# A change to a kernel

A Trainium2 kernel in raw Bass for eight cores. Each change is traced through the code before it is run; then its result is given, and at the end why.

## The inputs

From the reference program:

~~~python
kernel_name = 'mk_recurrent_d1_jaxref_1024_8783a4'
~~~

The reference program's inputs, by name, type and shape, before any split over the cores:

~~~text
L0_attn_x: float32 [8, 4096, 1024]
L0_attn_decay_logit: float32 [1024]
L0_attn_W: float32 [1024, 1024]
L0_attn_b: float32 [1024]
L0_attn_conv_w: float32 [1024, 1, 5]
L0_attn_conv_b: float32 [1024]
L0_ffn_cn_w1: float32 [1024, 1024]
L0_ffn_cn_b1: float32 [1024]
L0_ffn_cn_w2: float32 [1024, 512]
L0_ffn_cn_b2: float32 [512]
L0_ffn_cn_w3: float32 [512, 256]
L0_ffn_cn_b3: float32 [256]
L0_ffn_cn_w4: float32 [256, 1]
L0_ffn_cn_b4: float32 [1]
L0_ffn_gc_w1: float32 [1024, 512]
L0_ffn_gc_b1: float32 [512]
L0_ffn_gc_w2: float32 [512, 256]
L0_ffn_gc_b2: float32 [256]
L0_ffn_gc_w3: float32 [256, 1]
L0_ffn_gc_b3: float32 [1]
L0_ffn_adaptive_range: float32 [1]
~~~

## The kernel

This version passes the check below. Parts that the changes do not touch are left out, as marked.

~~~python
import numpy as np
from contextlib import ExitStack
import concourse.bass as bass
import concourse.mybir as mybir
from concourse.bass_utils import run_bass_kernel_spmd
F32 = mybir.dt.float32
BF16 = mybir.dt.bfloat16
AF = mybir.ActivationFunctionType
ALU = mybir.AluOpType
AX = mybir.AxisListType
P = 128
D = 1024
NCH = D // P
T = 4096
TT = 256
NT = T // TT
NB = T // P
EPS = 1e-5
N_CORES = 8
GROUPS = [(0,), (1,), (2, 3), (4, 5), (6, 7), (8, 9), (10, 11), (12, 13), (14,), (15,)]
def group_of(i):
    return [i in g for g in GROUPS].index(True)
SV_DL = 0
SV_BATT = 8
SV_CONVB = 16
SV_B1 = 24
SV_B2 = 32
SV_B3 = 36
SV_GB1 = 38
SV_GB2 = 42
SV_CW = 44
SV_W4 = 84
SV_G3 = 86
SV = 88
def build_nc():
    nc = bass.Bass("TRN2", target_bir_lowering=False)
    xt = nc.dram_tensor("x_t", [NT, P, NCH * TT], F32, kind="ExternalInput").ap()
    xr_h = nc.dram_tensor("x_n", [NT, P, 2 * D], F32, kind="ExternalInput").ap()
    wts_h = nc.dram_tensor("w_ret_t", [4, P, 2 * D], F32, kind="ExternalInput").ap()
    w1_h = nc.dram_tensor("cn_w1", [P, NCH, D], F32, kind="ExternalInput").ap()
    w2_h = nc.dram_tensor("cn_w2", [P, NCH, 512], F32, kind="ExternalInput").ap()
    w3_h = nc.dram_tensor("cn_w3", [P, 4, 256], F32, kind="ExternalInput").ap()
    g1_h = nc.dram_tensor("gc_w1", [P, NCH, 512], F32, kind="ExternalInput").ap()
    g2_h = nc.dram_tensor("gc_w2", [P, 4, 256], F32, kind="ExternalInput").ap()
    sv_h = nc.dram_tensor("svec", [P, SV], F32, kind="ExternalInput").ap()
    sr_h = nc.dram_tensor("srow", [1, 4], F32, kind="ExternalInput").ap()
    yt = nc.dram_tensor("y_t", [NT, P, NCH * TT], F32, kind="ExternalOutput").ap()
    scr = nc.dram_tensor("scr_stats", [NB * 2 * P], F32, kind="Internal").ap()
    uses = [0] * 8
    slot = {}
    held = [None] * 8
    def place(key, bank):
        slot[key] = (bank, uses[bank], held[bank])
        uses[bank] += 1
        held[bank] = key
# ... lines 56 to 101 left out
    with ExitStack() as ctx:
        e_ = ctx.enter_context
        def sb(name, shape, dt):
            return e_(nc.sbuf_tensor(name, shape, dt))
        def sem(name):
            return e_(nc.semaphore(name))
        wtsb = sb("wtsb", [P, NCH, D], BF16)
        w1b = sb("w1b", [P, NCH, D], BF16)
        wy = sb("wy", [P, 4, D], BF16)
        w2b = sb("w2b", [P, NCH, 512], BF16)
        w3b = sb("w3b", [P, 4, 256], BF16)
        w4b = sb("w4b", [P, 2, P], BF16)
        gw2b = sb("gw2b", [P, 4, 256], BF16)
        gw3b = sb("gw3b", [P, 2, P], BF16)
        diag = sb("diag", [P, 40, P], BF16)
        svec = sb("svec_s", [P, SV], F32)
        srb = sb("srb", [P, 4], F32)
        a_t = sb("a_t", [P, NCH], F32)
        a_s = sb("a_s", [P, NCH], F32)
        oma = sb("oma", [P, NCH], F32)
        bsum = sb("bsum", [P, NCH], F32)
# ... lines 123 to 126 left out
        carry = sb("carry", [P, NCH], F32)
        ones_f = sb("ones_f", [P, P], F32)
        sel = sb("sel", [P, 4], F32)
        gcvb = sb("gcvb", [P, NCH], BF16)
        gch1b = sb("gch1b", [P, 4], BF16)
        gch2b = sb("gch2b", [P, 2], BF16)
        bnst = sb("bnst", [P, 4, 2, 6], F32)
        sd = sb("sd", [P, NB], F32)
        stat = sb("stat", [P, NT, 2, 2], F32)
        mrT = [sb(f"mrT{i}", [P, 32], F32) for i in range(2)]
        rm = sb("rm", [P, NB], F32)
        rmsum = sb("rmsum", [P, 1], F32)
        MR = sb("MR", [P, 512], F32)
        xn = [sb(f"xn{i}", [P, NCH * TT], F32) for i in range(3)]
        xnb = [sb(f"xnb{i}", [P, NCH, TT + 4], BF16) for i in range(2)]
        scanb = sb("scanb", [P, NCH, TT], F32)
        svb = sb("svb", [P, NCH, TT], BF16)
        Us = sb("Us", [P, NCH, TT], F32)
        Vs = sb("Vs", [P, NCH, TT], F32)
        h1 = [sb(f"h1_{i}", [P, NCH, TT], BF16) for i in range(2)]
        h2 = [sb(f"h2_{i}", [P, 4, TT], BF16) for i in range(2)]
        h3 = [sb(f"h3_{i}", [P, 2, TT], BF16) for i in range(2)]
        pre = sb("pre", [P, 4, 2, TT], F32)
        tk = [sb(f"tk{i}", [P, TT], F32) for i in range(3)]
        kt = [sb(f"kt{i}", [P, TT], F32) for i in range(2)]
        al2 = sb("al2", [P, TT], F32)
        be2 = sb("be2", [P, TT], F32)
        al3, be3 = kt
        sv_ = [sb(f"sret{i}", [P, NCH * TT], F32) for i in range(2)]
        Zb = sb("Zb", [P, NCH * TT], F32)
        xsum = sb("xsum", [P, 4, TT], BF16)
        xr = [sb(f"xr{i}", [P, NCH * TT], F32) for i in range(2)]
        pb = [e_(nc.psum_tensor(f"pb{i}", [P, 512], F32)) for i in range(8)]
        gw1b = sv_[1][:].bitcast(BF16).rearrange("p (c m) -> p c m", c=NCH)
        vs_flat = Vs[:].rearrange("p c t -> p (c t)")
        ring = [xr[0], xr[1], Zb, vs_flat, xn[2]]
        z_sb = scanb[:, 0, :]
        spread = scanb[:].rearrange("p c t -> p (c t)")
        ident = Us[:, 0, 0:P]
        def ct(t):
            return t[:].rearrange("p (c t) -> p c t", c=NCH)
        def bl(t):
            return t[:, :].rearrange("p (b f) -> p b f", b=2)
        def by_tile(t):
            return t[:].rearrange("p (t b) -> p t b", b=2)
        s_small = sem("s_small")
        s_w1 = sem("s_w1")
        s_w2 = sem("s_w2")
        s_w3 = sem("s_w3")
        s_g1 = sem("s_g1")
        s_g2 = sem("s_g2")
# ... lines 178 to 187 left out
        s_full = [sem(f"s_full{i}") for i in range(8)]
        s_at = sem("s_at")
        s_set = sem("s_set")
        s_diag = sem("s_diag")
# ... lines 192 to 194 left out
        s_id = sem("s_id")
# ... lines 196 to 203 left out
        s_gd = sem("s_gd")
        s_ga = sem("s_ga")
        s_ln1 = sem("s_ln1")
        s_xn = sem("s_xn")
        s_cast = sem("s_cast")
        s_halo = sem("s_halo")
        s_scan = sem("s_scan")
        s_car = sem("s_car")
        s_sv = sem("s_sv")
        s_xs = sem("s_xs")
        s_sh = sem("s_sh")
        s_snap = sem("s_snap")
        s_ku = sem("s_ku")
# ... lines 217 to 224 left out
        s_ev = sem("s_ev")
# ... lines 226 to 230 left out
        block = e_(nc.Block())
        def emptied(key):
            if key == "gz":
                return s_gd, 2
# ... lines 235 to 251 left out
        def _(sync):
            sync.dma_start(out=svec[:], in_=sv_h).then_inc(s_small, 16)
            sync.dma_start(out=srb[:], in_=sr_h.broadcast_to([P, 4])).then_inc(s_small, 16)
            def ring_load(i):
                if i >= 5:
                    sync.wait_ge(s_z, i - 4)
                sync.dma_start(out=ring[i % 5][:, :], in_=xr_h[i]).then_inc(s_rl[i % 5], 16)
            def x_load(k):
                sync.dma_start(out=xn[k % 3][:], in_=xt[k]).then_inc(s_x[k % 3], 16)
            def w_load(i):
                if i >= 2:
                    sync.wait_ge(s_wc, i - 1)
                sync.dma_start(out=sv_[i % 2][:], in_=wts_h[i]).then_inc(s_wst[i % 2], 16)
            def mr_load(k):
                if k >= 3:
                    sync.wait_ge(s_xn, k)
                sync.wait_ge(s_scr, 128)
                sync.dma_start(
                    out=MR[:], in_=scr[k * 512:(k + 1) * 512].partition_broadcast(P)).then_inc(s_mr, 16)
            def mean_spread(k):
                sync.wait_ge(s_mr, 16 * (k - 1))
                sync.dma_start(out=ct(xn[k % 3]), in_=MR[:, 0:TT].unsqueeze(1).broadcast_to([P, NCH, TT])
                               ).then_inc(s_nm[k % 3], 16)
            ring_load(0)
            x_load(0)
            ring_load(1)
            ring_load(2)
            x_load(1)
            ring_load(3)
            ring_load(4)
# ... lines 282 to 285 left out
            w_load(2)
            ring_load(10)
            ring_load(11)
            w_load(3)
            for i in range(12, NT):
                ring_load(i)
            for h in range(2):
                sync.wait_ge(s_mrT, h + 1)
                dst = scr[h * 4096:(h + 1) * 4096].rearrange("(j i q) -> i j q", i=4, q=32)
                for i in range(4):
                    sync.dma_start(out=dst[i], in_=mrT[h][32 * i:32 * i + 32, :]).then_inc(s_scr, 16)
            mr_load(2)
            for k in range(NT):
                if k + 2 < NT:
                    if k == 0:
                        sync.wait_ge(s_z, 15)
                    else:
                        sync.wait_ge(s_out3, k)
                    mean_spread(k + 2)
                if k + 3 < NT:
                    mr_load(k + 3)
                if k == NT - 1:
                    sync.wait_ge(s_out3, NT - 2)
                    sync.dma_start(out=xn[(NT - 3) % 3][:], in_=xt[NT - 1]).then_inc(s_xl, 16)
                if k >= 1:
                    sync.wait_ge(s_xa[(k - 1) % 2], 16 * ((k - 1) // 2 + 1))
                    sync.dma_start(out=yt[k - 1], in_=xr[(k - 1) % 2][:]).then_inc(s_out[(k - 1) % 2], 16)
            for h in range(2):
                sync.wait_ge(s_fin, NT + h)
                sync.dma_start(
                    out=yt[NT - 1].rearrange("p (g h f) -> p g h f", g=2, h=2)[:, :, h, :],
                    in_=xr[(NT - 1) % 2][:].rearrange("p (g h f) -> p g h f", g=2, h=2)[:, :, h, :]
                ).then_inc(s_out[(NT - 1) % 2], 16)
            sync.wait_ge(s_out[0], 16 * (NT // 2))
            sync.wait_ge(s_out[1], 16 * (NT // 2 + 1))
        @block.gpsimd
        def _(pool):
            pool.dma_start(out=w1b[:], in_=w1_h).then_inc(s_w1, 16)
            pool.memset(ident, 1.0).then_inc(s_id, 1)
            pool.wait_ge(s_id, 1)
            pool.affine_select(out=ident, in_=ident, pattern=[[1, P]], compare_op=ALU.is_equal, fill=0.0,
                               base=0, channel_multiplier=-1).then_inc(s_id, 1)
            pool.wait_ge(s_small, 32)
            for i in range(40):
                d = pool.affine_select(
                    out=diag[:, i, :],
                    in_=svec[:, SV_CW + i:SV_CW + i + 1].broadcast_to([P, P]),
                    pattern=[[1, P]], compare_op=ALU.is_equal, fill=0.0,
                    base=0, channel_multiplier=-1)
            d.then_inc(s_diag, 1)
            def halo(k):
                if k + 1 < NT:
                    pool.wait_ge(s_xn, k + 2)
                    pool.tensor_copy(out=xnb[k % 2][:, :, TT + 2:TT + 4], in_=ct(xn[(k + 1) % 3])[:, :, 0:2])
                    if k >= 1:
                        pool.wait_ge(s_ev, 4 * k)
                    pool.tensor_copy(out=xnb[(k + 1) % 2][:, :, 0:2],
                                     in_=ct(xn[k % 3])[:, :, TT - 2:TT]).then_inc(s_halo, 1)
                else:
                    pool.wait_ge(s_ev, 4 * (k - 1))
                    pool.memset(xnb[k % 2][:, :, TT + 2:TT + 4], 0.0).then_inc(s_halo, 1)
            def add_x(k):
                pool.wait_ge(s_nm[k % 3], 16 * ((k - 2) // 3 + 1))
                pool.dma_start(out=xn[k % 3][:], in_=xt[k], accum_op=ALU.add).then_inc(s_xc[k % 3], 16)
            def add_residual(k):
                pool.wait_ge(s_fin, k + 1)
                pool.dma_start(out=xr[k % 2][:], in_=xt[k], accum_op=ALU.add).then_inc(s_xa[k % 2], 16)
            pool.memset(xnb[0][:, :, 0:2], 0.0)
            pool.wait_ge(s_r, 2)
            pool.dma_start(out=w2b[:], in_=w2_h).then_inc(s_w2, 16)
            pool.dma_start(out=w3b[:], in_=w3_h).then_inc(s_w3, 16)
            halo(0)
            pool.wait_ge(s_r, 4)
            pool.dma_start(out=gw2b[:], in_=g2_h).then_inc(s_g2, 16)
            pool.wait_ge(s_wc, 4)
            pool.dma_start(out=gw1b, in_=g1_h).then_inc(s_g1, 16)
            for k in range(NT):
                if k + 2 < NT:
                    add_x(k + 2)
                if k + 1 < NT:
                    halo(k + 1)
                if k >= 1:
                    add_residual(k - 1)
        @block.scalar
        def _(act):
            act.wait_ge(s_small, 32)
            act.activation(out=a_t[:], in_=svec[:, SV_DL:SV_DL + 8], func=AF.Tanh, scale=0.5).then_inc(s_at, 1)
            def filled(key):
                b, before, _ = slot[key]
                act.wait_ge(s_full[b], before + 1)
                return pb[b]
            def root(g):
                a, b = 2 * GROUPS[g][0], 2 * GROUPS[g][-1] + 2
                act.wait_ge(s_ve, g + 1)
                act.activation(out=sd[:, a:b], in_=sd[:, a:b], func=AF.Sqrt).then_inc(s_sq, 1)
            def cast_x(k):
                act.wait_ge(s_xn, k + 1)
                act.activation(out=xnb[k % 2][:, :, 2:TT + 2], in_=ct(xn[k % 3]), func=AF.Copy).then_inc(s_cast, 1)
            def cast_scan(k):
                act.wait_ge(s_scan, k + 1)
                act.activation(out=svb[:], in_=scanb[:], func=AF.Copy).then_inc(s_sv, 1)
            def gelu_u(k, j):
                bank = filled(("u", k, j))
                for m in (0, 1):
                    act.activation(out=h1[1][:, 2 * j + m, :], in_=bank[:, m * TT:(m + 1) * TT], func=AF.Gelu,
                                   bias=svec[:, SV_B1 + 2 * j + m:SV_B1 + 2 * j + m + 1]).then_inc(s_h1[0], 1)
            def snap(k, j):
                act.wait_ge(s_sh, 4 * k + j + 1)
                if k >= 1:
                    act.wait_ge(s_vr, 4 * (k - 1) + j + 1)
                act.activation(out=pb[slot[("v", k, j)][0]][:], in_=pb[slot[("u", k, j)][0]][:],
                               func=AF.Copy).then_inc(s_snap, 1)
            def keep_u(k, j):
                bank = filled(("u", k, j))
                if k >= 1:
                    act.wait_ge(s_pm, 8 * (k - 1) + 4 + j + 1)
                act.activation(out=Us[:, 2 * j:2 * j + 2, :], in_=bank[:].rearrange("p (c t) -> p c t", c=2),
                               func=AF.Copy).then_inc(s_ku, 1)
            def gelu_pre(k, c, j):
                n = 8 * k + 4 * (c - 1) + j
                act.wait_ge(s_pre, n + 1)
                for m in (0, 1):
                    act.activation(out=h1[0][:, 2 * j + m, :], in_=pre[:, n % 4, m, :], func=AF.Gelu,
                                   bias=svec[:, SV_B1 + 2 * j + m:SV_B1 + 2 * j + m + 1]).then_inc(s_h1[c], 1)
            def gelu2(k, c, d):
                bank = filled(("l2", k, c, d))
                for m in (0, 1):
                    e = 2 * d + m
                    act.activation(out=h2[c == 0][:, e, :], in_=bank[:, m * TT:(m + 1) * TT], func=AF.Gelu,
                                   bias=svec[:, SV_B2 + e:SV_B2 + e + 1]).then_inc(s_h2[c], 1)
            def gelu3(k, c):
                bank = filled(("l3", k, c))
                for m in (0, 1):
                    act.activation(out=h3[c == 0][:, m, :], in_=bank[:, m * TT:(m + 1) * TT], func=AF.Gelu,
                                   bias=svec[:, SV_B3 + m:SV_B3 + m + 1]).then_inc(s_h3[c], 1)
            def tanh_k(k, c):
                bank = filled(("l4", k, c))
                act.activation(out=tk[c][:], in_=bank[:, 0:TT], func=AF.Tanh, scale=0.5,
                               bias=half_b[:, 0:1]).then_inc(s_tk[c], 1)
            def evict(k, d):
                bank = filled(("a", k, d))
                if d == 0 and k >= 2:
                    act.wait_ge(s_fin, k - 1)
                for m in (0, 1):
                    e = 2 * d + m
                    a = act.activation(out=ct(sv_[k % 2])[:, e, :], in_=bank[:, m * TT:(m + 1) * TT],
                                       func=AF.Identity, bias=bsum[:, e:e + 1])
                a.then_inc(s_ev, 1)
            def tanh_out(k):
                act.wait_ge(s_out3, k + 1)
                act.activation(out=Zb[:], in_=Zb[:], func=AF.Silu).then_inc(s_tg, 1)
# ... lines 437 to 481 left out
            for k in range(NT):
# ... lines 483 to 497 left out
                if k + 1 < NT:
                    for j in range(4):
                        snap(k + 1, j)
                    gelu_pre(k, 2, 0)
                    gelu_u(k + 1, 0)
                    keep_u(k + 1, 0)
                    gelu_pre(k, 2, 1)
                    for j in range(1, 4):
                        gelu_u(k + 1, j)
                    keep_u(k + 1, 1)
                    gelu_pre(k, 2, 2)
                    gelu_pre(k, 2, 3)
                    gelu2(k + 1, 0, 0)
                    keep_u(k + 1, 2)
                    keep_u(k + 1, 3)
                    gelu2(k + 1, 0, 1)
                    cast_scan(k + 1)
                    gelu3(k + 1, 0)
                    gelu2(k, 2, 0)
                    tanh_k(k + 1, 0)
                else:
                    for j in range(4):
                        gelu_pre(k, 2, j)
                    gelu2(k, 2, 0)
                gelu2(k, 2, 1)
# ... lines 523 to 529 left out
        def _(dve):
# ... lines 531 to 544 left out
            def settle(inst):
                inst.then_inc(s_kd, 1)
                n_kd[0] += 1
                dve.wait_ge(s_kd, n_kd[0])
            def stats(g):
                for i in GROUPS[g]:
                    dve.wait_ge(s_rl[i % 5], 16 * (i // 5 + 1))
                    for b in range(2):
                        for h in range(2):
                            n = dve.bn_stats(out=bnst[:, 2 * (i % 2) + b, h, :],
                                             in_=bl(ring[i % 5])[:, b, h * 512:(h + 1) * 512])
                n.then_inc(s_bn, 1)
                dve.wait_ge(s_bn, g + 1)
                for i in GROUPS[g]:
                    for b in range(2):
                        n = dve.bn_aggr(out=stat[:, i, :, b], in_=bnst[:, 2 * (i % 2) + b, :, :])
                n.then_inc(s_ag, 1)
                dve.wait_ge(s_ag, g + 1)
                a, b = GROUPS[g][0], GROUPS[g][-1] + 1
                dve.tensor_scalar(out=by_tile(sd)[:, a:b, :], in0=stat[:, a:b, 1, :], scalar1=float(EPS),
                                  scalar2=None, op0=ALU.add).then_inc(s_ve, 1)
            def inverse(g):
                a, b = GROUPS[g][0], GROUPS[g][-1] + 1
                dve.wait_ge(s_sq, g + 1)
                dve.reciprocal(out=stat[:, a:b, 1, :], in_=by_tile(sd)[:, a:b, :]).then_inc(s_r, 1)
            def turn(h):
                dve.wait_ge(s_r, group_of(8 * h + 7) + 1)
                settle(dve.tensor_scalar(out=stat[:, 8 * h:8 * h + 8, 0, :], in0=stat[:, 8 * h:8 * h + 8, 0, :],
                                         scalar1=-1.0, scalar2=None, op0=ALU.mult))
                dve.transpose(out=mrT[h][:],
                              in_=stat[:, 8 * h:8 * h + 8, :, :].rearrange("p t s b -> p (t s b)")).then_inc(s_mrT, 1)
            def spread_out(k):
                dve.wait_ge(s_id, 2)
                if k == 0:
                    dve.tensor_copy(out=sel[:], in_=ident[:, 0:P:32])
                dve.wait_ge(s_r, group_of(k) + 1)
                for b in range(2):
                    for s in range(2):
                        n = 4 * k + 2 * b + s
                        i = dve.tensor_scalar(out=spread[:, n * P:(n + 1) * P], in0=ident,
                                              scalar1=stat[:, k, s, b:b + 1], scalar2=None, op0=ALU.mult)
                i.then_inc(s_spread, 1)
            def normalise(k):
                if k < 2:
                    x4 = xn[k % 3][:].rearrange("p (c b q) -> p c b q", c=NCH, b=2)
                    bank, before, _ = slot[("mr", k)]
                    dve.wait_ge(s_full[bank], before + 1)
                    mr4 = pb[bank][:].rearrange("p (b s q) -> p b s q", b=2, s=2)
                    dve.wait_ge(s_x[k % 3], 16)
                    dve.tensor_sub(out=x4, in0=x4,
                                   in1=mr4[:, :, 0, :].unsqueeze(1).broadcast_to([P, NCH, 2, P])).then_inc(s_ln1, 1)
                    dve.wait_ge(s_ln1, k + 1)
                    dve.tensor_mul(out=x4, in0=x4,
                                   in1=mr4[:, :, 1, :].unsqueeze(1).broadcast_to([P, NCH, 2, P])).then_inc(s_xn, 1)
                else:
                    dve.wait_ge(s_xc[k % 3], 16 * ((k - 2) // 3 + 1))
                    dve.tensor_mul(out=ct(xn[k % 3]), in0=ct(xn[k % 3]),
                                   in1=MR[:, TT:2 * TT].unsqueeze(1).broadcast_to([P, NCH, TT])).then_inc(s_xn, 1)
            def pair_sum(k):
                dve.wait_ge(s_cast, k + 1)
                if k >= 1:
                    dve.wait_ge(s_sh, 4 * k)
                x = xnb[k % 2]
                dve.tensor_add(out=xsum[:], in0=x[:, 0:4, 2:TT + 2], in1=x[:, 4:8, 2:TT + 2]).then_inc(s_xs, 1)
            def scan(k):
                dve.wait_ge(s_xn, max(k + 1, 2))
                if k >= 1:
                    dve.wait_ge(s_sv, k)
                    dve.wait_ge(s_car, k)
                for c in range(NCH):
                    s = dve.tensor_tensor_scan(
                        out=scanb[:, c, :], data0=a_s[:, c:c + 1].broadcast_to([P, TT]),
                        data1=ct(xn[k % 3])[:, c, :], initial=carry[:, c:c + 1], op0=ALU.mult, op1=ALU.add)
                s.then_inc(s_scan, 1)
                dve.wait_ge(s_scan, k + 1)
                dve.tensor_copy(out=carry[:], in_=scanb[:, :, TT - 1]).then_inc(s_car, 1)
            def scale_w(i):
                dve.wait_ge(s_wst[i % 2], 16 * (i // 2 + 1))
                for b in range(2):
                    c = 2 * i + b
                    w = dve.tensor_scalar(out=wtsb[:, c, :], in0=bl(sv_[i % 2])[:, b, :],
                                          scalar1=oma[:, c:c + 1], scalar2=None, op0=ALU.mult)
                w.then_inc(s_wc, 1)
            def halves(bank):
                return bank[:].rearrange("p (c t) -> p c t", c=2)
            def pair(t):
                return t[:].unsqueeze(1).broadcast_to([P, 2, TT])
            def whole(t):
                return t[:].unsqueeze(1).broadcast_to([P, NCH, TT])
            def coupling(c):
                return dve.tensor_scalar(out=tk[c][:], in0=tk[c][:], scalar1=c1col[:], scalar2=c0col[:],
                                         op0=ALU.mult, op1=ALU.add)
            def cycle1(k):
                dve.wait_ge(s_tk[0], k + 1)
                settle(coupling(0))
                def mul(j):
                    b, before, _ = slot[("v", k, j)]
                    dve.wait_ge(s_full[b], before + 1)
                    if k >= 1:
                        dve.wait_ge(s_h1[2], 8 * (k - 1) + 2 * j + 2)
                    dve.tensor_mul(out=pre[:, j, :, :], in0=pair(tk[0]), in1=halves(pb[b])).then_inc(s_pm, 1)
                def add(j, n):
                    dve.wait_ge(s_pm, 8 * k + j + n)
                    dve.wait_ge(s_ku, 4 * k + j + n)
                    p = pre[:, j:j + n, :, :].rearrange("p a b t -> p (a b) t")
                    dve.tensor_add(out=p, in0=p, in1=Us[:, 2 * j:2 * (j + n), :]).then_inc(s_pre, n)
# ... lines 651 to 657 left out
            def cycle2(k):
# ... lines 659 to 664 left out
                def v_mul(j):
                    if k >= 1:
                        dve.wait_ge(s_pre, 8 * k)
                    dve.tensor_mul(out=Vs[:, 2 * j:2 * j + 2, :], in0=pair(be2),
                                   in1=halves(pb[slot[("v", k, j)][0]])).then_inc(s_vr, 1)
                def u_mul(j, n):
                    dve.wait_ge(s_h1[1], 8 * k + 2 * (j + n))
                    dve.tensor_mul(out=pre[:, j:j + n, :, :].rearrange("p a b t -> p (a b) t"),
                                   in0=al2[:].unsqueeze(1).broadcast_to([P, 2 * n, TT]),
                                   in1=Us[:, 2 * j:2 * (j + n), :]).then_inc(s_pm, n)
                def add(j, n):
                    dve.wait_ge(s_vr, 4 * k + j + n)
                    dve.wait_ge(s_pm, 8 * k + 4 + j + n)
                    p = pre[:, j:j + n, :, :].rearrange("p a b t -> p (a b) t")
                    dve.tensor_add(out=p, in0=p, in1=Vs[:, 2 * j:2 * (j + n), :]).then_inc(s_pre, n)
# ... lines 680 to 689 left out
            def coefficients(k):
                dve.wait_ge(s_tk[2], k + 1)
                settle(coupling(2))
                dve.tensor_mul(out=kt[0][:], in0=tk[2][:], in1=be2[:])
                settle(dve.tensor_mul(out=kt[1][:], in0=tk[2][:], in1=al2[:]))
                dve.tensor_sub(out=al3[:], in0=al2[:], in1=kt[0][:])
                settle(dve.tensor_add(out=be3[:], in0=be2[:], in1=kt[1][:]))
            def rotate(k):
                x = xn[k % 3]
                dve.tensor_mul(out=ct(Zb), in0=whole(al3), in1=ct(x))
                dve.wait_ge(s_halo, k + 1)
                dve.wait_ge(s_cast, k + 1)
                dve.tensor_mul(out=ct(x), in0=whole(be3), in1=ct(x)).then_inc(s_zm, 1)
                dve.wait_ge(s_zm, k + 1)
                dve.tensor_add(out=ct(Zb)[:, 0:2, :], in0=ct(Zb)[:, 0:2, :], in1=ct(x)[:, 4:6, :])
                dve.tensor_sub(out=ct(Zb)[:, 2:4, :], in0=ct(Zb)[:, 2:4, :], in1=ct(x)[:, 6:8, :])
                dve.tensor_sub(out=ct(Zb)[:, 4:6, :], in0=ct(Zb)[:, 4:6, :], in1=ct(x)[:, 0:2, :])
                dve.tensor_add(out=ct(Zb)[:, 6:8, :], in0=ct(Zb)[:, 6:8, :],
                               in1=ct(x)[:, 2:4, :]).then_inc(s_out3, 1)
            def rotate_half(k, h):
                x = xn[k % 3]
                u, w = slice(2 * h, 2 * h + 2), slice(4 + 2 * h, 6 + 2 * h)
                both = [ct(b).rearrange("p (g h d) t -> p g h d t", g=2, h=2)[:, :, h, :, :] for b in (Zb, x)]
                def four(b):
                    return b[:].unsqueeze(1).unsqueeze(1).broadcast_to([P, 2, 2, TT])
                dve.tensor_mul(out=both[0], in0=four(al3), in1=both[1])
                dve.wait_ge(s_halo, k + 1)
                dve.wait_ge(s_cast, k + 1)
                dve.tensor_mul(out=both[1], in0=four(be3), in1=both[1]).then_inc(s_zm, 1)
                dve.wait_ge(s_zm, k + 1 + h)
                first, second = (ALU.add, ALU.subtract) if h == 0 else (ALU.subtract, ALU.add)
                dve.tensor_tensor(out=ct(Zb)[:, u, :], in0=ct(Zb)[:, u, :], in1=ct(x)[:, w, :], op=first)
                dve.tensor_tensor(out=ct(Zb)[:, w, :], in0=ct(Zb)[:, w, :], in1=ct(x)[:, u, :],
                                  op=second).then_inc(s_out3, 1)
            def finish_half(k, h):
                dve.wait_ge(s_tg, k + 1 + h)
                dve.wait_ge(s_ev, 4 * k + 4)
                g, s, x, o = [ct(b).rearrange("p (g h d) t -> p g h d t", g=2, h=2)[:, :, h, :, :]
                              for b in (Zb, sv_[k % 2], xn[(k - 2) % 3], xr[k % 2])]
                dve.tensor_mul(out=g, in0=g, in1=s).then_inc(s_f2, 1)
                dve.wait_ge(s_f2, h + 1)
                dve.wait_ge(s_xl, 16)
                dve.wait_ge(s_out[k % 2], 16 * (k // 2))
                dve.tensor_add(out=o, in0=g, in1=x).then_inc(s_fin, 1)
            def finish(k):
                dve.wait_ge(s_tg, k + 1)
                dve.wait_ge(s_ev, 4 * k + 4)
                if k >= 2:
                    dve.wait_ge(s_out[k % 2], 16 * (k // 2))
                dve.tensor_mul(out=xr[k % 2][:], in0=Zb[:], in1=sv_[k % 2][:]).then_inc(s_fin, 1)
# ... lines 740 to 750 left out
            dve.tensor_sub(out=w1b[:, 4:6, :], in0=w1b[:, 4:6, :], in1=w1b[:, 0:2, :])
            dve.tensor_sub(out=w1b[:, 2:4, :], in0=w1b[:, 2:4, :], in1=w1b[:, 6:8, :]).then_inc(s_wx, 1)
            pair_sum(0)
            stats(2)
            inverse(2)
            normalise(1)
            scan(0)
            stats(3)
            inverse(3)
            scale_w(0)
            scale_w(1)
            stats(4)
            inverse(4)
# ... lines 764 to 770 left out
            for g in range(7, 10):
                stats(g)
                inverse(g)
            turn(1)
            dve.wait_ge(s_r, len(GROUPS))
            settle(dve.tensor_mul(out=by_tile(rm), in0=stat[:, :, 0, :], in1=stat[:, :, 1, :]))
            dve.reduce_sum(out=rmsum[:], in_=rm[:], axis=AX.X)
            dve.wait_ge(s_sv, 1)
            dve.wait_ge(s_car, 1)
            dve.wait_ge(s_z, NT)
            dve.tensor_copy(out=z_sb, in_=pb[6][:, 0:256]).then_inc(s_gd, 1)
            dve.wait_ge(s_full[4], slot["gz"][1] + 1)
            dve.tensor_scalar(out=gcvb[:], in0=pb[4][:, 0:8], scalar1=pb[4][:, 8:9], scalar2=float(1.0 / T),
                              op0=ALU.add, op1=ALU.mult).then_inc(s_gd, 1)
# ... lines 785 to 788 left out
            for k in range(NT):
# ... lines 790 to 794 left out
                    pair_sum(k + 1)
                cycle2(k)
                if k + 1 < NT:
                    scan(k + 1)
                if k + 2 < NT:
                    normalise(k + 2)
                if k >= 1:
                    finish(k - 1)
            coefficients(NT - 1)
            rotate_half(NT - 1, 0)
            rotate_half(NT - 1, 1)
            finish_half(NT - 1, 0)
            finish_half(NT - 1, 1)
        @block.tensor
        def _(pe):
            def empty(key):
                b, _, before = slot[key]
                if before is not None:
                    pe.wait_ge(*emptied(before))
                return pb[b], s_full[b]
            def z_sum(i):
                pe.wait_ge(s_r, group_of(i) + 1)
                for b in range(2):
                    for q in range(4):
                        n = 2 * i + b
                        m = pe.matmul(out=pb[6][32 * q:32 * q + 32, 0:256],
                                      lhsT=stat[:, i, 1, b:b + 1].broadcast_to([P, 32]),
                                      rhs=bl(ring[i % 5])[:, b, q * 256:(q + 1) * 256],
                                      start=(n == 0), stop=(n == NB - 1))
                m.then_inc(s_z, 1)
            def spread_rows(k):
                bank, full = empty(("mr", k))
                pe.wait_ge(s_spread, k + 1)
                for n in range(4):
                    i = pe.matmul(out=bank[:, n * P:(n + 1) * P], lhsT=ones_f[:],
                                  rhs=spread[:, (4 * k + n) * P:(4 * k + n + 1) * P], start=True, stop=True)
                i.then_inc(full, 1)
            def product(bank, j, parts, first=True, whole_bank=False):
                for m in (0, 1):
                    e = slice((2 * j + m) * P, (2 * j + m + 1) * P)
                    for n, (w, x) in enumerate(parts):
                        i = pe.matmul(out=bank[:, m * TT:(m + 1) * TT], lhsT=w[:, e], rhs=x,
                                      start=(first and n == 0 and not (whole_bank and m == 1)),
                                      stop=(n == len(parts) - 1), skip_group_check=whole_bank)
                return i
            def y_net(k, j):
                b = slot[("v", k, j)][0]
                pe.wait_ge(s_snap, 4 * k + j + 1)
                x = xnb[k % 2]
                product(pb[b], j, [(wy[:, n, :], x[:, c, 2:TT + 2]) for n, c in enumerate((0, 1, 6, 7))],
                        first=False, whole_bank=True).then_inc(s_full[b], 1)
            def s_net(k, j):
                bank, _ = empty(("u", k, j))
                if j == 0:
                    pe.wait_ge(s_xs, k + 1)
                product(bank, j, [(w1b[:, c, :], xsum[:, n, :]) for n, c in enumerate((0, 1, 6, 7))],
                        whole_bank=True).then_inc(s_sh, 1)
            def u_net(k, j):
                bank, full = pb[slot[("u", k, j)][0]], s_full[slot[("u", k, j)][0]]
                pe.wait_ge(s_snap, 4 * k + j + 1)
                product(bank, j, [(w1b[:, c, :], xnb[k % 2][:, c, 2:TT + 2]) for c in range(2, 6)],
                        first=False, whole_bank=True).then_inc(full, 1)
            def layer2_half(k, c, d):
                bank, full = empty(("l2", k, c, d))
                for m in (0, 1):
                    e = 2 * d + m
                    for cc in range(NCH):
                        if e == 0 and cc % 2 == 0:
                            pe.wait_ge(s_h1[c], 8 * k + cc + 2)
                        i = pe.matmul(out=bank[:, m * TT:(m + 1) * TT], lhsT=w2b[:, cc, e * P:(e + 1) * P],
                                      rhs=h1[c == 0][:, cc, :], start=(cc == 0), stop=(cc == NCH - 1))
                i.then_inc(full, 1)
            def layer2(k, c):
                layer2_half(k, c, 0)
                layer2_half(k, c, 1)
            def layer3(k, c):
                bank, full = empty(("l3", k, c))
                for m in (0, 1):
                    for cc in range(4):
                        if m == 0 and cc % 2 == 0:
                            pe.wait_ge(s_h2[c], 4 * k + cc + 2)
                        i = pe.matmul(out=bank[:, m * TT:(m + 1) * TT], lhsT=w3b[:, cc, m * P:(m + 1) * P],
                                      rhs=h2[c == 0][:, cc, :], start=(cc == 0), stop=(cc == 3))
                i.then_inc(full, 1)
            def layer4(k, c):
                bank, full = empty(("l4", k, c))
                for cc in range(2):
                    pe.wait_ge(s_h3[c], 2 * k + cc + 1)
                    i = pe.matmul(out=bank[:, 0:TT], lhsT=w4b[:, cc, :], rhs=h3[c == 0][:, cc, :],
                                  start=(cc == 0), stop=(cc == 1))
                i.then_inc(full, 1)
            def attention(k, e):
                key = ("a", k, e // 2)
                bank, full = empty(key) if e % 2 == 0 else (pb[slot[key][0]], s_full[slot[key][0]])
                if e == 0:
                    pe.wait_ge(s_sv, k + 1)
                o = bank[:, (e % 2) * TT:(e % 2 + 1) * TT]
                for c in range(NCH):
                    pe.matmul(out=o, lhsT=wtsb[:, c, e * P:(e + 1) * P], rhs=svb[:, c, :],
                              start=(c == 0), stop=False)
                if e == 0:
                    pe.wait_ge(s_halo, k + 1)
                for t in range(5):
                    i = pe.matmul(out=o, lhsT=diag[:, e * 5 + t, :], rhs=xnb[k % 2][:, e, t:t + TT],
                                  start=False, stop=(t == 4))
                if e % 2 == 1:
                    i.then_inc(full, 1)
            def written(b):
                pe.matmul(out=pb[b][:], lhsT=ones_f[:], rhs=ones_f[:].unsqueeze(1).broadcast_to([P, 4, P]),
                          start=True, stop=True)
            pe.wait_ge(s_set, 1)
            for b in (1, 3, 5):
# ... lines 907 to 913 left out
            pe.wait_ge(s_wy, 1)
            pe.wait_ge(s_cast, 1)
            for j in range(3):
                s_net(0, j)
# ... lines 918 to 922 left out
            z_sum(3)
            pe.wait_ge(s_xn, 2)
            written(7)
            s_net(0, 3)
# ... lines 927 to 938 left out
            pe.wait_ge(s_wc, 4)
            pe.wait_ge(s_diag, 1)
            for e in range(4):
                attention(0, e)
# ... lines 943 to 950 left out
            for h in range(2):
                pe.matmul(out=bank[:, h:NCH:2], lhsT=z_sb[:, h * P:(h + 1) * P], rhs=sel[:], start=True, stop=True)
            pe.matmul(out=bank[:, 8:9], lhsT=ones_f[:], rhs=rmsum[:], start=True, stop=True).then_inc(full, 1)
            bank, full = empty("g1")
            pe.wait_ge(s_gd, 2)
# ... lines 956 to 977 left out
            for k in range(NT):
# ... lines 979 to 994 left out
                if k + 1 < NT:
                    pe.wait_ge(s_cast, k + 2)
                    for j in range(4):
                        s_net(k + 1, j)
# ... lines 999 to 1015 left out
def kernel(**inputs):
    x = np.asarray(inputs["L0_attn_x"], dtype=np.float32)
    W = np.asarray(inputs["L0_attn_W"], dtype=np.float32)
    svec = np.zeros((P, SV), dtype=np.float32)
    def col_layout(v, nch):
        return np.ascontiguousarray(np.asarray(v, dtype=np.float32).reshape(nch, P).T)
    svec[:, SV_DL:SV_DL + 8] = col_layout(inputs["L0_attn_decay_logit"], 8)
    svec[:, SV_BATT:SV_BATT + 8] = col_layout(inputs["L0_attn_b"], 8)
    svec[:, SV_CONVB:SV_CONVB + 8] = col_layout(inputs["L0_attn_conv_b"], 8)
    svec[:, SV_B1:SV_B1 + 8] = col_layout(inputs["L0_ffn_cn_b1"], 8)
    svec[:, SV_B2:SV_B2 + 4] = col_layout(inputs["L0_ffn_cn_b2"], 4)
    svec[:, SV_B3:SV_B3 + 2] = col_layout(inputs["L0_ffn_cn_b3"], 2)
    svec[:, SV_GB1:SV_GB1 + 4] = col_layout(inputs["L0_ffn_gc_b1"], 4)
    svec[:, SV_GB2:SV_GB2 + 2] = col_layout(inputs["L0_ffn_gc_b2"], 2)
    cw = np.asarray(inputs["L0_attn_conv_w"], np.float32).reshape(D, 5)
    svec[:, SV_CW:SV_CW + 40] = cw.reshape(NCH, P, 5).transpose(1, 0, 2).reshape(P, 40)
    svec[:, SV_W4:SV_W4 + 2] = col_layout(inputs["L0_ffn_cn_w4"], 2)
    svec[:, SV_G3:SV_G3 + 2] = col_layout(inputs["L0_ffn_gc_w3"], 2)
    srow = np.zeros((1, 4), dtype=np.float32)
    srow[0, 0] = np.asarray(inputs["L0_ffn_cn_b4"], np.float32).reshape(())
    srow[0, 1] = np.asarray(inputs["L0_ffn_gc_b3"], np.float32).reshape(())
    srow[0, 2] = np.asarray(inputs["L0_ffn_adaptive_range"], np.float32).reshape(())
    def w_layout(w, nch):
        w = np.asarray(w, np.float32)
        return np.ascontiguousarray(w.reshape(nch, P, w.shape[1]).transpose(1, 0, 2))
    common = {
        "w_ret_t": np.ascontiguousarray(
            W.T.reshape(4, 2, P, D).transpose(0, 2, 1, 3).reshape(4, P, 2 * D)),
        "cn_w1": w_layout(inputs["L0_ffn_cn_w1"], NCH),
        "cn_w2": w_layout(inputs["L0_ffn_cn_w2"], NCH),
# ... lines 1046 to 1068 left out
~~~

## The check

Each version is built for the chip and then run in the instruction-level simulator with its race detector on. The run must end, and the outputs must be finite and agree with the reference within bounds. A version can fail by a data race, a semaphore race, a deadlock, NaN or inf, wrong values, a read of memory that it has not written, or a refusal by the build. The simulator fills memory that was never written with NaN and refuses most reads of bytes that still belong to an earlier tile.

## Change 1, to the kernel above

~~~diff
--- before.py
+++ after.py
@@ -31,7 +31,8 @@
 SV_CW = 44
 SV_W4 = 84
 SV_G3 = 86
-SV = 88
+SV_C4 = 88
+SV = 120
 def build_nc():
     nc = bass.Bass("TRN2", target_bir_lowering=False)
     xt = nc.dram_tensor("x_t", [NT, P, NCH * TT], F32, kind="ExternalInput").ap()
@@ -111,9 +112,10 @@
         w2b = sb("w2b", [P, NCH, 512], BF16)
         w3b = sb("w3b", [P, 4, 256], BF16)
         w4b = sb("w4b", [P, 2, P], BF16)
-        gw2b = sb("gw2b", [P, 4, 256], BF16)
-        gw3b = sb("gw3b", [P, 2, P], BF16)
-        diag = sb("diag", [P, 40, P], BF16)
+        diag = sb("diag", [P, 16, P], BF16)
+        taps = sb("taps", [P, 32, 32], BF16)
+        fold = sb("fold", [P, 32], F32)
+        xq = sb("xq", [P, 4, NCH, TT], BF16)
         svec = sb("svec_s", [P, SV], F32)
         srb = sb("srb", [P, 4], F32)
         a_t = sb("a_t", [P, NCH], F32)
@@ -130,11 +132,8 @@
         gcvb = sb("gcvb", [P, NCH], BF16)
         gch1b = sb("gch1b", [P, 4], BF16)
         gch2b = sb("gch2b", [P, 2], BF16)
-        bnst = sb("bnst", [P, 4, 2, 6], F32)
-        sd = sb("sd", [P, NB], F32)
         stat = sb("stat", [P, NT, 2, 2], F32)
         mrT = [sb(f"mrT{i}", [P, 32], F32) for i in range(2)]
-        rm = sb("rm", [P, NB], F32)
         rmsum = sb("rmsum", [P, 1], F32)
         MR = sb("MR", [P, 512], F32)
         xn = [sb(f"xn{i}", [P, NCH * TT], F32) for i in range(3)]
@@ -160,6 +159,11 @@
         gw1b = sv_[1][:].bitcast(BF16).rearrange("p (c m) -> p c m", c=NCH)
         vs_flat = Vs[:].rearrange("p c t -> p (c t)")
         ring = [xr[0], xr[1], Zb, vs_flat, xn[2]]
+        gw2b = xsum
+        gw3b = h3[0][:, :, 0:P]
+        bnst = kt[0][:, 0:48].rearrange("p (a b c) -> p a b c", a=4, b=2)
+        sd = kt[1][:, 0:NB]
+        rm = kt[1][:, NB:2 * NB]
         z_sb = scanb[:, 0, :]
         spread = scanb[:].rearrange("p c t -> p (c t)")
         ident = Us[:, 0, 0:P]
@@ -168,7 +172,7 @@
         def bl(t):
             return t[:, :].rearrange("p (b f) -> p b f", b=2)
         def by_tile(t):
-            return t[:].rearrange("p (t b) -> p t b", b=2)
+            return t[:, :].rearrange("p (t b) -> p t b", b=2)
         s_small = sem("s_small")
         s_w1 = sem("s_w1")
         s_w2 = sem("s_w2")
@@ -207,6 +211,10 @@
         s_xn = sem("s_xn")
         s_cast = sem("s_cast")
         s_halo = sem("s_halo")
+        s_right = sem("s_right")
+        s_xq = [sem(f"s_xq{i}") for i in range(2)]
+        s_lead = sem("s_lead")
+        s_fold = sem("s_fold")
         s_scan = sem("s_scan")
         s_car = sem("s_car")
         s_sv = sem("s_sv")
@@ -272,6 +280,20 @@
                 sync.wait_ge(s_mr, 16 * (k - 1))
                 sync.dma_start(out=ct(xn[k % 3]), in_=MR[:, 0:TT].unsqueeze(1).broadcast_to([P, NCH, TT])
                                ).then_inc(s_nm[k % 3], 16)
+            def quads(k, h):
+                if k >= 1:
+                    key = ("a", k - 1, 2 * h + 1)
+                    sync.wait_ge(s_full[slot[key][0]], slot[key][1] + 1)
+                    sync.wait_ge(s_halo, k)
+                else:
+                    sync.wait_ge(s_lead, 1)
+                sync.wait_ge(s_cast, k + 1)
+                for q in range(4):
+                    w = TT if q < 3 else TT - 1
+                    for r in range(4):
+                        sync.dma_start(out=xq[32 * q:32 * q + 32, r, 4 * h:4 * h + 4, 0:w],
+                                       in_=xnb[k % 2][32 * r:32 * r + 32, 4 * h:4 * h + 4, q:q + w]
+                                       ).then_inc(s_xq[h], 16)
             ring_load(0)
             x_load(0)
             ring_load(1)
@@ -295,13 +317,19 @@
                 for i in range(4):
                     sync.dma_start(out=dst[i], in_=mrT[h][32 * i:32 * i + 32, :]).then_inc(s_scr, 16)
             mr_load(2)
+            quads(0, 0)
+            quads(0, 1)
             for k in range(NT):
+                if k + 1 < NT:
+                    quads(k + 1, 0)
                 if k + 2 < NT:
                     if k == 0:
                         sync.wait_ge(s_z, 15)
                     else:
                         sync.wait_ge(s_out3, k)
                     mean_spread(k + 2)
+                if k + 1 < NT:
+                    quads(k + 1, 1)
                 if k + 3 < NT:
                     mr_load(k + 3)
                 if k == NT - 1:
@@ -326,43 +354,48 @@
             pool.affine_select(out=ident, in_=ident, pattern=[[1, P]], compare_op=ALU.is_equal, fill=0.0,
                                base=0, channel_multiplier=-1).then_inc(s_id, 1)
             pool.wait_ge(s_small, 32)
-            for i in range(40):
-                d = pool.affine_select(
+            for i in range(16):
+                c = SV_CW + 5 * (i // 2) + 3 + i % 2
+                pool.affine_select(
                     out=diag[:, i, :],
-                    in_=svec[:, SV_CW + i:SV_CW + i + 1].broadcast_to([P, P]),
+                    in_=svec[:, c:c + 1].broadcast_to([P, P]),
                     pattern=[[1, P]], compare_op=ALU.is_equal, fill=0.0,
                     base=0, channel_multiplier=-1)
-            d.then_inc(s_diag, 1)
+            pool.wait_ge(s_id, 2)
+            pool.tensor_add(out=fold[:], in0=ident[:, 0:32], in1=ident[:, 32:64]).then_inc(s_fold, 1)
+            for q in (2, 3):
+                pool.wait_ge(s_fold, q - 1)
+                pool.tensor_add(out=fold[:], in0=fold[:], in1=ident[:, 32 * q:32 * q + 32]).then_inc(s_fold, 1)
+            pool.wait_ge(s_fold, 3)
+            pool.tensor_mul(out=taps[:], in0=fold[:].unsqueeze(1).broadcast_to([P, 32, 32]),
+                            in1=svec[:, SV_C4:SV_C4 + 32].unsqueeze(2).broadcast_to([P, 32, 32])).then_inc(s_diag, 1)
+            pool.memset(xq[:, :, :, TT - 1:TT], 0.0)
             def halo(k):
-                if k + 1 < NT:
-                    pool.wait_ge(s_xn, k + 2)
-                    pool.tensor_copy(out=xnb[k % 2][:, :, TT + 2:TT + 4], in_=ct(xn[(k + 1) % 3])[:, :, 0:2])
-                    if k >= 1:
-                        pool.wait_ge(s_ev, 4 * k)
-                    pool.tensor_copy(out=xnb[(k + 1) % 2][:, :, 0:2],
-                                     in_=ct(xn[k % 3])[:, :, TT - 2:TT]).then_inc(s_halo, 1)
-                else:
-                    pool.wait_ge(s_ev, 4 * (k - 1))
-                    pool.memset(xnb[k % 2][:, :, TT + 2:TT + 4], 0.0).then_inc(s_halo, 1)
+                pool.wait_ge(s_xn, k + 1)
+                if k >= 1:
+                    pool.wait_ge(s_ev, 4 * k)
+                pool.tensor_copy(out=xnb[(k + 1) % 2][:, :, 0:2],
+                                 in_=ct(xn[k % 3])[:, :, TT - 2:TT]).then_inc(s_halo, 1)
             def add_x(k):
                 pool.wait_ge(s_nm[k % 3], 16 * ((k - 2) // 3 + 1))
                 pool.dma_start(out=xn[k % 3][:], in_=xt[k], accum_op=ALU.add).then_inc(s_xc[k % 3], 16)
             def add_residual(k):
                 pool.wait_ge(s_fin, k + 1)
                 pool.dma_start(out=xr[k % 2][:], in_=xt[k], accum_op=ALU.add).then_inc(s_xa[k % 2], 16)
-            pool.memset(xnb[0][:, :, 0:2], 0.0)
+            pool.memset(xnb[0][:, :, 0:2], 0.0).then_inc(s_lead, 1)
             pool.wait_ge(s_r, 2)
             pool.dma_start(out=w2b[:], in_=w2_h).then_inc(s_w2, 16)
             pool.dma_start(out=w3b[:], in_=w3_h).then_inc(s_w3, 16)
             halo(0)
             pool.wait_ge(s_r, 4)
+            pool.wait_ge(s_sh, 4)
             pool.dma_start(out=gw2b[:], in_=g2_h).then_inc(s_g2, 16)
             pool.wait_ge(s_wc, 4)
             pool.dma_start(out=gw1b, in_=g1_h).then_inc(s_g1, 16)
             for k in range(NT):
                 if k + 2 < NT:
                     add_x(k + 2)
-                if k + 1 < NT:
+                if k + 2 < NT:
                     halo(k + 1)
                 if k >= 1:
                     add_residual(k - 1)
@@ -501,12 +534,11 @@
                     gelu_pre(k, 2, 0)
                     gelu_u(k + 1, 0)
                     keep_u(k + 1, 0)
-                    gelu_pre(k, 2, 1)
                     for j in range(1, 4):
                         gelu_u(k + 1, j)
                     keep_u(k + 1, 1)
-                    gelu_pre(k, 2, 2)
-                    gelu_pre(k, 2, 3)
+                    for j in range(1, 4):
+                        gelu_pre(k, 2, j)
                     gelu2(k + 1, 0, 0)
                     keep_u(k + 1, 2)
                     keep_u(k + 1, 3)
@@ -600,6 +632,15 @@
                     dve.wait_ge(s_xc[k % 3], 16 * ((k - 2) // 3 + 1))
                     dve.tensor_mul(out=ct(xn[k % 3]), in0=ct(xn[k % 3]),
                                    in1=MR[:, TT:2 * TT].unsqueeze(1).broadcast_to([P, NCH, TT])).then_inc(s_xn, 1)
+            def right_edge(k):
+                if k >= 2:
+                    dve.wait_ge(s_ev, 4 * (k - 1))
+                if k + 1 < NT:
+                    dve.wait_ge(s_xn, k + 2)
+                    dve.tensor_copy(out=xnb[k % 2][:, :, TT + 2:TT + 4],
+                                    in_=ct(xn[(k + 1) % 3])[:, :, 0:2]).then_inc(s_right, 1)
+                else:
+                    dve.memset(xnb[k % 2][:, :, TT + 2:TT + 4], 0.0).then_inc(s_right, 1)
             def pair_sum(k):
                 dve.wait_ge(s_cast, k + 1)
                 if k >= 1:
@@ -697,7 +738,7 @@
             def rotate(k):
                 x = xn[k % 3]
                 dve.tensor_mul(out=ct(Zb), in0=whole(al3), in1=ct(x))
-                dve.wait_ge(s_halo, k + 1)
+                dve.wait_ge(s_halo, min(k + 1, NT - 1))
                 dve.wait_ge(s_cast, k + 1)
                 dve.tensor_mul(out=ct(x), in0=whole(be3), in1=ct(x)).then_inc(s_zm, 1)
                 dve.wait_ge(s_zm, k + 1)
@@ -713,7 +754,7 @@
                 def four(b):
                     return b[:].unsqueeze(1).unsqueeze(1).broadcast_to([P, 2, 2, TT])
                 dve.tensor_mul(out=both[0], in0=four(al3), in1=both[1])
-                dve.wait_ge(s_halo, k + 1)
+                dve.wait_ge(s_halo, min(k + 1, NT - 1))
                 dve.wait_ge(s_cast, k + 1)
                 dve.tensor_mul(out=both[1], in0=four(be3), in1=both[1]).then_inc(s_zm, 1)
                 dve.wait_ge(s_zm, k + 1 + h)
@@ -754,6 +795,7 @@
             stats(2)
             inverse(2)
             normalise(1)
+            right_edge(0)
             scan(0)
             stats(3)
             inverse(3)
@@ -774,7 +816,7 @@
             turn(1)
             dve.wait_ge(s_r, len(GROUPS))
             settle(dve.tensor_mul(out=by_tile(rm), in0=stat[:, :, 0, :], in1=stat[:, :, 1, :]))
-            dve.reduce_sum(out=rmsum[:], in_=rm[:], axis=AX.X)
+            dve.reduce_sum(out=rmsum[:], in_=rm, axis=AX.X)
             dve.wait_ge(s_sv, 1)
             dve.wait_ge(s_car, 1)
             dve.wait_ge(s_z, NT)
@@ -798,6 +840,8 @@
                     scan(k + 1)
                 if k + 2 < NT:
                     normalise(k + 2)
+                if k + 1 < NT:
+                    right_edge(k + 1)
                 if k >= 1:
                     finish(k - 1)
             coefficients(NT - 1)
@@ -891,12 +935,18 @@
                 o = bank[:, (e % 2) * TT:(e % 2 + 1) * TT]
                 for c in range(NCH):
                     pe.matmul(out=o, lhsT=wtsb[:, c, e * P:(e + 1) * P], rhs=svb[:, c, :],
-                              start=(c == 0), stop=False)
+                              start=(c == 0), stop=False, skip_group_check=True)
+                if e % 4 == 0:
+                    pe.wait_ge(s_xq[e // 4], 256 * (k + 1))
+                for r in range(4):
+                    pe.matmul(out=o[32 * r:32 * r + 32, :], lhsT=taps[:, 4 * e + r, :], rhs=xq[:, r, e, :],
+                              start=False, stop=False, skip_group_check=True)
                 if e == 0:
-                    pe.wait_ge(s_halo, k + 1)
-                for t in range(5):
-                    i = pe.matmul(out=o, lhsT=diag[:, e * 5 + t, :], rhs=xnb[k % 2][:, e, t:t + TT],
-                                  start=False, stop=(t == 4))
+                    pe.wait_ge(s_right, k + 1)
+                pe.matmul(out=o[:, TT - 1:TT], lhsT=diag[:, 2 * e, :], rhs=xnb[k % 2][:, e, TT + 2:TT + 3],
+                          start=False, stop=False, skip_group_check=True)
+                i = pe.matmul(out=o, lhsT=diag[:, 2 * e + 1, :], rhs=xnb[k % 2][:, e, 4:TT + 4],
+                              start=False, stop=True, skip_group_check=True)
                 if e % 2 == 1:
                     i.then_inc(full, 1)
             def written(b):
@@ -1029,6 +1079,7 @@
     svec[:, SV_GB2:SV_GB2 + 2] = col_layout(inputs["L0_ffn_gc_b2"], 2)
     cw = np.asarray(inputs["L0_attn_conv_w"], np.float32).reshape(D, 5)
     svec[:, SV_CW:SV_CW + 40] = cw.reshape(NCH, P, 5).transpose(1, 0, 2).reshape(P, 40)
+    svec[:, SV_C4:SV_C4 + 32] = cw[:, 0:4].reshape(NCH, 4, 32, 4).transpose(3, 2, 0, 1).reshape(P, 32)
     svec[:, SV_W4:SV_W4 + 2] = col_layout(inputs["L0_ffn_cn_w4"], 2)
     svec[:, SV_G3:SV_G3 + 2] = col_layout(inputs["L0_ffn_gc_w3"], 2)
     srow = np.zeros((1, 4), dtype=np.float32)
~~~

### Trace

1. Hunks in order.
 - `svec` widens to 120 columns (`SV_C4`).
 - `diag` shrinks from 40 to 16; `taps`, `fold` and `xq` are new. `gw2b`, `gw3b`, `bnst`, `sd` and `rm` become views of `xsum`, `h3[0]` and `kt`; `by_tile` slices its argument.
 - New semaphores: `s_right`, `s_xq[2]`, `s_lead`, `s_fold`.
 - Sync gains `quads` (32 DMAs per tile).
 - Pool builds 16 diagonals, `fold` and `taps`, clears the last `xq` column, and keeps only the left halo. The `gw2b` load waits for `s_sh` 4.
 - ACT moves `gelu_pre(k, 2, 1)` later.
 - DVE gains `right_edge`; the rotate waits become `min(k + 1, NT - 1)`.
 - PE replaces five taps by four 32-column matmuls, a one-column matmul and tap 4.
 - The host fills `SV_C4`.

2. Space, in bytes per partition. The weights through `w4b` take 51712. `diag`, `taps`, `fold`, `xq` and `svec` add 4096+2048+128+16384+480, giving 74848. The small tensors, `ones_f`, `stat`, `mrT` and `MR` reach 78144. `xn` and `xnb` reach 111040. From `scanb` through `h3` the total is 154048. `pre`, `tk`, `kt`, `al2` and `be2` reach 169408. `sv_`, `Zb`, `xsum` and `xr` reach 212416. The Trainium skill gives about 208 KiB usable, so only a few hundred remain for four unseen lines that hold small columns such as `half_b`. Tight, but no printed line exceeds it.

3. Is the tap algebra right? `xq[32q+i, r, c, t]` = `xnb[32r+i, c, t+q]`. The host array has row 32q+i and column 4c+r, and `fold[32q+i, j]` is 1 when i = j. So `taps[:, 4*e+r, :]` sums taps 0 to 3 into partitions 32r to 32r+31. For q=3 the width is 255, so column 258 of `xnb` is not copied. The row's last column stays zero, and `diag[:, 2*e, :]` adds tap 3 from column TT+2. `diag` index 2e+1 is tap 4. The values agree.

4. Do the partial matmuls accumulate legally? The c==0 matmul sets the bits of its columns in all four quadrants, and later ones with `start=False` add. A 32-wide output at partition 32r is the shape `z_sum` already uses. PE matmuls complete in program order by the Trainium skill, so the added writes land in turn.

5. Is `xq` overwritten or read early? `quads(k, h)` waits for the fill of `("a", k-1, 2h+1)`, for `s_halo` k and `s_cast` k+1. For k=0 it waits for `s_lead`, which follows the `xq` memset on each Pool core. Each half issues 16 DMAs of 16, and PE waits for 256(k+1): 256, then 2304 at k=8, then 4096. The next batch starts only after attention consumed the last, so no two batches share a count. Closed by the `s_full` wait.

6. Right and left edges. `right_edge(k+1)` in DVE iteration k waits for `s_ev` 4k, which `finish(k-1)` demands on the next lines anyway, so it adds no cycle. `halo` now runs for 0 to 14, fifteen increments; `min(k + 1, NT - 1)` gives 15 at k=14 and k=15. `right_edge` reads `xn[(k+1)%3]` on DVE before rotate scales it on the same queue, after the `s_xn` wait.

7. Aliases. `xsum` is read by `s_net(0, 3)` before `s_sh` 4, so the load follows. `pair_sum(1)` rewrites it after `cycle1(0)`, whose coupling needs the gate result (`c0col`), hence after the gate's matmuls. `h3[0]` is written by `gelu3(0, 1)`, also after that result. `kt` is first rewritten in the main loop, after the statistics on the same DVE queue.

8. The ACT reorder: does `gelu_u(k+1, 1)` need `gelu_pre(k, 2, 1)`? `u_net` needs `s_snap` only, and `keep_u(k+1, 1)` needs `s_pm` from `u_mul`, which waits for `s_h1[1]`. Increments of `s_h1[2]` keep their order. Nothing printed depends on the old place.

9. Could the prologue hang? `quads(0, 0)` stands after `mr_load(2)`, so it needs `s_scr` 128, hence `turn(1)` and every statistics group. `ring_load(15)` needs `s_z` 11. `attention(0, 0)` now waits for `s_xq[0]` 256, so `z_sum(0)` to `z_sum(10)` must precede it on PE, and all `root(g)` must precede the first `evict(0, ·)` on ACT. Those lines (927 to 938, 437 to 481) are left out. It stays open as a possible deadlock.

10. `ident` is a new Pool input: `pool.tensor_add(out=fold[:], in0=ident[:, 0:32], in1=ident[:, 32:64])`, twice more for q=2 and 3. It is `Us[:, 0, 0:P]`, and `keep_u(0, 0)` on ACT writes `Us[:, 0:2, :]`. Which wait puts that write after Pool's reads? `keep_u(0, 0)` waits for the u fill; at k=0 it has no `s_pm` wait. The fill follows `u_net`, `s_snap`, `s_sh`, `s_xs`, `s_cast`, `s_xn`, `s_spread`, and then `s_id` 2. `s_id` 2 is Pool's increment before the fold reads. `s_w1` comes from a DMA issued earlier still.

11. Other Pool signals after the reads are `s_fold` (waited by Pool itself), `s_diag` (PE, before attention(0)), `s_lead` (sync), `s_w2`, `s_w3`, `s_halo`, `s_g2`, `s_g1`, `s_xc` and `s_xa`. In the printed lines none leads to `u_net(0, 0)` or `keep_u(0, 0)`. The old DVE readers of `ident` were covered by PE's wait for `s_xs` 1 in `s_net(0, 0)`; Pool's are not. That `sel` was copied out of `ident` suggests `Us` is overwritten before the gate, so before attention's later signals. In time the fold reads would probably finish long before, but that is no order. ACT's prologue lines are left out and could hold such a wait.

12. Ranking. Values, counts, loop waits and aliases close. Two doubts remain: the unordered Pool read of `ident` against the write of `Us` by `keep_u(0, 0)`, and the longer prologue chain for `quads(0, ·)`. The first follows from printed waits, the second hangs wholly on unseen order. The forecast is a data race on `Us`, with moderate confidence.

Verdict before the run: it fails with a data race (chance of passing: 42 in 100).

### Result

The version failed with a data race.

~~~text
RaceCondition: Single-core race (core 0)
WRITE(Us) without proper synchronization with prior op READ(Us) which is Pool instruction #24, but this WRITE is only synchronized with Pool instructions through #7.
Prior Instruction I-844 :  PL TensorTensor out=[dt.float32@fold_set:[[32, 128], [1, 32]]] in=[dt.float32@Us_set:[[2048, 128], [1, 32]], dt.float32@Us_set+32:[[2048, 128], [1, 32]]] op=AluOpType.add  update:S[s_fold]++1
Current Instruction I-986 : ACT Activation out=[dt.float32@Us_set:[[2048, 128], [1, 512]]] in=[dt.float32@pb0_set:[[512, 128], [1, 512]], 0, 1, 0] func=ActivationFunctionType.Copy  update:S[s_ku]++1
~~~

## Trying a fix

Steps 10 and 11 found this fault: I-844 is a `fold` add reading `ident`, I-986 is `keep_u(0, 0)` writing `Us`, ordered only through Pool #7, before read #24. `keep_u(0, 0)` must wait for `s_fold` 3, which covers all three adds.

~~~diff
--- before.py
+++ after.py
@@ -433,4 +433,6 @@
                 if k >= 1:
                     act.wait_ge(s_pm, 8 * (k - 1) + 4 + j + 1)
+                elif j == 0:
+                    act.wait_ge(s_fold, 3)
                 act.activation(out=Us[:, 2 * j:2 * j + 2, :], in_=bank[:].rearrange("p (c t) -> p c t", c=2),
                                func=AF.Copy).then_inc(s_ku, 1)
~~~

Each later `fold` add waits for the earlier one, so `s_fold` 3 puts all reads of `ident` before the write of `Us`. Pool reaches it after `s_small` and `s_id` only, so the wait adds no cycle. It changes no count and takes no space. The open risk is step 9: `quads(0, 0)` stands behind every statistics group, and the left-out prologue may place `attention(0, 0)` or an eviction too early. That risk counts for less than the closed race. Chance of passing: 77 in 100.

The patched version deadlocked.

~~~text
DeadlockException: Deadlock detected!
simulate(): machine quiescent with 5 timeline(s) still parked — deadlock:
  Core 0: ACT waits for PE, PE waits for SP, SP waits for DVE, DVE waits for ACT.
  Core 0: ACT is stuck at I-1030 (EventSemaphore, just before kernel.py:466): s_full4 (Sem133) is 2 and must be >= 3. PE I-4914 (Matmult, kernel.py:950) would add 1, but comes 21 instructions after I-4893, where PE is stuck; 81 more instructions would add to it.
  Core 0: PE is stuck at I-4893 (EventSemaphore, just before kernel.py:944): s_xq0 (Sem159) is 0 and must be >= 256. SP I-97 (DMACopy, kernel.py:294) would add 16, but comes 9 instructions after I-88, where SP is stuck; 255 more instructions would add to it.
[cut]
~~~

### A second try, on top of the first

The race on `Us` is gone; the deadlock it hid now shows. PE is stuck in `attention(0, 0)` with `s_xq0` at 0 of 256. SP is stuck at I-88, nine instructions before I-97, the first copy of `quads(0, 0)`. Counting back over two waits, `mr_load(2)` with its wait and four copies, I-88 is the wait for `s_mrT` 2. That needs `turn(1)` and all groups on DVE, hence ACT's roots. ACT is stuck on `s_full4`, 2 of 3, likely in `evict` ahead of the last `root`, and PE must fill that bank. The change put `quads(0, 0)` behind `mr_load(2)`. Both first batches need only `s_lead` and `s_cast` 1, so they belong before the `s_mrT` waits. The message is cut after PE's entry.

~~~diff
--- before.py
+++ after.py
@@ -312,4 +312,6 @@
             for i in range(12, NT):
                 ring_load(i)
+            quads(0, 0)
+            quads(0, 1)
             for h in range(2):
                 sync.wait_ge(s_mrT, h + 1)
@@ -318,6 +320,4 @@
                     sync.dma_start(out=dst[i], in_=mrT[h][32 * i:32 * i + 32, :]).then_inc(s_scr, 16)
             mr_load(2)
-            quads(0, 0)
-            quads(0, 1)
             for k in range(NT):
                 if k + 1 < NT:
~~~

SP had passed every ring load before it stuck, so the new place is reachable without attention. `s_lead` comes early on Pool, and `pair_sum(0)` already waits for `s_cast` 1 before the `scale_w` calls that `w_load(3)` needs. PE can then fill the banks and free ACT for the roots. Counts and copied bytes stay the same. The remaining risk is a later fault in the main loop or in a left-out alias user. Chance of passing: 80 in 100.

The patched version passed the check.

The pass confirms that both faults are gone; the patched version was not run on a chip. The patch cures both and keeps the change. It gives up some freedom: ACT holds `Us` for Pool, and the `s_mrT` copies queue behind 32 others. `s_fold` 3 is not the only possible signal: `s_diag` 1 follows the same adds. Pool also passes its own `s_fold` waits before it. The message does place ACT in `evict`: line 466 of the file that ran is the activation there, and the matmul at line 950 that would free it is the last of `attention`. That a `root` stands behind it, and that DVE waits for that `root`, is inferred, because ACT's prologue and DVE's entry in the message are not shown.

## Why change 1 failed

The rule for the race, from the message and the code, is that a write needs a wait reaching past an earlier read on another engine. Before the change the last Pool access of `ident` was the one that raised `s_id` 2, so the chain behind the u fill covered it. On a chip nothing would order the pair either; the engines run independently by the Trainium skill, so a late Pool would fold u values into `taps`.

The rule for the second fault, from its message, is that copies placed in an in-order queue inherit every wait ahead of them. If the consumer of those copies must run before such a wait can be met, the queues close a cycle. Before the change the attention of tile 0 needed no copy issued by sync behind the `s_mrT` waits.

The trace in hindsight. The forecast was right. Steps 10 and 11 decided it: they followed the waits behind `keep_u(0, 0)` back to `s_id` 2 and found that none printed reaches Pool's fold reads.

Step 9's "It stays open as a possible deadlock" was a second fault, which the race hid. With the race closed, the first try deadlocked with PE held at `s_xq0`. The patched version issues `quads(0, 0)` and `quads(0, 1)` before the `s_mrT` waits, so the chain through `s_scr` 128 is gone, and it passed. Step 9 named the condition on `root(g)` and `evict(0, ·)`; the message shows that DVE waits for ACT and ACT for PE, which fits it, but the lines that would show a `root` behind the first `evict` are left out. Step 12 ranked this doubt second, and both were real.

Whether step 2's remaining bytes hold the unseen small tensors was open, and the runs settle that the build fitted. Step 11 rested partly on ACT's unseen prologue; the first message shows no saving wait there.

To carry over. When a change adds a reader on another engine to a scratch view that shares a buffer with later data, such as `ident` in `Us`, trace the overwriting instruction's waits back and check that they reach an increment that can only be made once the new read is complete, not merely one made before it. When it adds copies to an in-order queue, check that no wait ahead of them needs their consumer.
